# Start-up reordering: SBUF layout, first DMAs, token-row hand-off, and early weight splits for chunk 0

A Trainium2 kernel in raw Bass, reviewed for correctness before it was run.

## The reference

~~~python
import numpy as np
import jax
import jax.numpy as jnp
def _softmax(x, axis=-1):
    return jax.nn.softmax(x, axis=axis)
def _gelu(x):
    return jax.nn.gelu(x, approximate=True)
def _silu(x):
    return jax.nn.silu(x)
def _sigmoid(x):
    return jax.nn.sigmoid(x)
def _layernorm(x, axis=-1, eps=1e-05):
    m = jnp.mean(x, axis=axis, keepdims=True)
    v = jnp.var(x, axis=axis, keepdims=True)
    return (x - m) / jnp.sqrt(v + eps)
def _scatter_add(tgt, idx, src, axis=0):
    return tgt.at[idx].add(src)
def _segment_sum(src, seg, n):
    return jax.ops.segment_sum(src, seg, n)
kernel_name = 'mk_prb_d1_jaxref_r4_c24616'
def setup_inputs(seed: int=0):
    np.random.seed(seed)
    _w = jnp.asarray
    def _L0_attn_setup():
        import jax, jax.numpy as jnp
        import numpy as np
        from functools import partial
        B, T, C = (4, 512, 512)
        H = C
        LAYER_IDX, TOTAL_LAYERS = (12, 24)
        def wkv_v4(k, v, w, u):
            w_eff = -jnp.exp(w)
            kT = jnp.swapaxes(k, 0, 1)
            vT = jnp.swapaxes(v, 0, 1)
            Bn, Hn = (k.shape[0], k.shape[2])
            aa = jnp.zeros((Bn, Hn), k.dtype)
            bb = jnp.zeros((Bn, Hn), k.dtype)
            pp = jnp.full((Bn, Hn), -1e+38, k.dtype)
            def step(carry, kv_t):
                aa, bb, pp = carry
                kt, vt = kv_t
                ww = u + kt
                p = jnp.maximum(pp, ww)
                e1 = jnp.exp(pp - p)
                e2 = jnp.exp(ww - p)
                y = (e1 * aa + e2 * vt) / (e1 * bb + e2)
                ww2 = w_eff + pp
                p2 = jnp.maximum(ww2, kt)
                e1b = jnp.exp(ww2 - p2)
                e2b = jnp.exp(kt - p2)
                return ((e1b * aa + e2b * vt, e1b * bb + e2b, p2), y)
            _, yT = jax.lax.scan(step, (aa, bb, pp), (kT, vT))
            return jnp.swapaxes(yT, 0, 1)
        key = jax.random.key(seed)
        ks = jax.random.split(key, 8)
        x = jax.random.normal(ks[0], (B, T, C), dtype=jnp.float32)
        li, tl = (float(LAYER_IDX), float(TOTAL_LAYERS))
        ar_c = jnp.arange(C, dtype=jnp.float32)
        mu_k = (ar_c / C) ** (1.0 - li / tl)
        mu_r = mu_k / 2.0
        mu_v = mu_k + 0.3 * li / (tl - 1.0)
        ar_h = jnp.arange(H, dtype=jnp.float32)
        wkv_w = -5.0 + 8.0 * (ar_h / (H - 1)) ** (0.7 + 1.3 * li / (tl - 1.0))
        wkv_u = 0.5 * ((jnp.arange(1, H + 1) % 3).astype(jnp.float32) - 1.0) + jnp.log(0.3)
        s = 1.0 / np.sqrt(C)
        Wr = jax.random.normal(ks[1], (H, C), jnp.float32) * s
        Wk = jax.random.normal(ks[2], (H, C), jnp.float32) * s
        Wv = jax.random.normal(ks[3], (H, C), jnp.float32) * s
        Wo = jax.random.normal(ks[4], (C, H), jnp.float32) * s
        return {'x': x, 'mu_r': mu_r, 'mu_k': mu_k, 'mu_v': mu_v, 'wkv_w': wkv_w, 'wkv_u': wkv_u, 'Wr': Wr, 'Wk': Wk, 'Wv': Wv, 'Wo': Wo}
    _L0_attn_in = _L0_attn_setup()
    def _L0_ffn_setup():
        import jax, jax.numpy as jnp
        import numpy as np
        B, S, D, H = (4, 512, 512, 2048)
        def fwht(x):
            orig_shape = x.shape
            n = orig_shape[-1]
            x = x.reshape(-1, n)
            h = 1
            while h < n:
                xb = x.reshape(-1, n // (2 * h), 2, h)
                a = xb[:, :, 0, :]
                b = xb[:, :, 1, :]
                x = jnp.stack([a + b, a - b], axis=2).reshape(-1, n)
                h *= 2
            scale = jnp.asarray(1.0 / np.sqrt(n), dtype=x.dtype)
            return (x * scale).reshape(orig_shape)
        key = jax.random.key(seed)
        kx, k1, k2, k3 = jax.random.split(key, 4)
        x = jax.random.normal(kx, (B, S, D), dtype=jnp.float32)
        W1 = jax.random.normal(k1, (H, D), dtype=jnp.float32) * (1.0 / np.sqrt(D))
        W2 = jax.random.normal(k2, (D, H), dtype=jnp.float32) * (1.0 / np.sqrt(H))
        W3 = jax.random.normal(k3, (H, D), dtype=jnp.float32) * (1.0 / np.sqrt(D))
        return {'x': x, 'W1': W1, 'W2': W2, 'W3': W3}
    _L0_ffn_in = _L0_ffn_setup()
    _d = {'L0_attn_x': _L0_attn_in['x'], 'L0_attn_mu_r': _L0_attn_in['mu_r'], 'L0_attn_mu_k': _L0_attn_in['mu_k'], 'L0_attn_mu_v': _L0_attn_in['mu_v'], 'L0_attn_wkv_w': _L0_attn_in['wkv_w'], 'L0_attn_wkv_u': _L0_attn_in['wkv_u'], 'L0_attn_Wr': _L0_attn_in['Wr'], 'L0_attn_Wk': _L0_attn_in['Wk'], 'L0_attn_Wv': _L0_attn_in['Wv'], 'L0_attn_Wo': _L0_attn_in['Wo'], 'L0_ffn_W1': _L0_ffn_in['W1'], 'L0_ffn_W2': _L0_ffn_in['W2'], 'L0_ffn_W3': _L0_ffn_in['W3']}
    _x0 = _d['L0_attn_x']
    _d['L0_attn_x'] = jax.random.normal(jax.random.fold_in(jax.random.key(seed), 1), (4, 2048, 512), dtype=_x0.dtype)
    del _x0
    return _d
def reference(L0_attn_x, L0_attn_mu_r, L0_attn_mu_k, L0_attn_mu_v, L0_attn_wkv_w, L0_attn_wkv_u, L0_attn_Wr, L0_attn_Wk, L0_attn_Wv, L0_attn_Wo, L0_ffn_W1, L0_ffn_W2, L0_ffn_W3):
    def _L0_attn_ref(x, mu_r, mu_k, mu_v, wkv_w, wkv_u, Wr, Wk, Wv, Wo):
        import jax, jax.numpy as jnp
        import numpy as np
        from functools import partial
        B, T, C = (4, 512, 512)
        H = C
        LAYER_IDX, TOTAL_LAYERS = (12, 24)
        def wkv_v4(k, v, w, u):
            w_eff = -jnp.exp(w)
            kT = jnp.swapaxes(k, 0, 1)
            vT = jnp.swapaxes(v, 0, 1)
            Bn, Hn = (k.shape[0], k.shape[2])
            aa = jnp.zeros((Bn, Hn), k.dtype)
            bb = jnp.zeros((Bn, Hn), k.dtype)
            pp = jnp.full((Bn, Hn), -1e+38, k.dtype)
            def step(carry, kv_t):
                aa, bb, pp = carry
                kt, vt = kv_t
                ww = u + kt
                p = jnp.maximum(pp, ww)
                e1 = jnp.exp(pp - p)
                e2 = jnp.exp(ww - p)
                y = (e1 * aa + e2 * vt) / (e1 * bb + e2)
                ww2 = w_eff + pp
                p2 = jnp.maximum(ww2, kt)
                e1b = jnp.exp(ww2 - p2)
                e2b = jnp.exp(kt - p2)
                return ((e1b * aa + e2b * vt, e1b * bb + e2b, p2), y)
            _, yT = jax.lax.scan(step, (aa, bb, pp), (kT, vT))
            return jnp.swapaxes(yT, 0, 1)
        shifted = jnp.pad(x, ((0, 0), (1, 0), (0, 0)))[:, :-1]
        xr = mu_r * x + (1.0 - mu_r) * shifted
        xk = mu_k * x + (1.0 - mu_k) * shifted
        xv = mu_v * x + (1.0 - mu_v) * shifted
        r = jnp.einsum('btc,hc->bth', xr, Wr)
        k = jnp.einsum('btc,hc->bth', xk, Wk)
        v = jnp.einsum('btc,hc->bth', xv, Wv)
        wkv = wkv_v4(k, v, wkv_w, wkv_u)
        return jnp.einsum('bth,ch->btc', jax.nn.sigmoid(r) * wkv, Wo)
    def _L0_ffn_ref(x, W1, W2, W3):
        import jax, jax.numpy as jnp
        import numpy as np
        B, S, D, H = (4, 512, 512, 2048)
        def fwht(x):
            orig_shape = x.shape
            n = orig_shape[-1]
            x = x.reshape(-1, n)
            h = 1
            while h < n:
                xb = x.reshape(-1, n // (2 * h), 2, h)
                a = xb[:, :, 0, :]
                b = xb[:, :, 1, :]
                x = jnp.stack([a + b, a - b], axis=2).reshape(-1, n)
                h *= 2
            scale = jnp.asarray(1.0 / np.sqrt(n), dtype=x.dtype)
            return (x * scale).reshape(orig_shape)
        up_gate = jnp.einsum('bsd,hd->bsh', x, W1)
        up_lin = jnp.einsum('bsd,hd->bsh', x, W3)
        hidden = jax.nn.silu(up_gate) * up_lin
        hidden = fwht(hidden)
        out = jnp.einsum('bsh,dh->bsd', hidden, W2)
        return out
    x = L0_attn_x
    xn = _layernorm(x, axis=-1)
    x = x + _L0_attn_ref(xn, L0_attn_mu_r, L0_attn_mu_k, L0_attn_mu_v, L0_attn_wkv_w, L0_attn_wkv_u, L0_attn_Wr, L0_attn_Wk, L0_attn_Wv, L0_attn_Wo) + _L0_ffn_ref(xn, L0_ffn_W1, L0_ffn_W2, L0_ffn_W3)
    return x
_drawn_inputs = setup_inputs
def setup_inputs(seed=0):
    import zlib
    import numpy as np
    out = dict(_drawn_inputs(seed))
    spreads = {}
    factors = {'L0_attn_mu_r': 3.509, 'L0_attn_wkv_u': 64.0}
    for name, (base, spread) in spreads.items():
        noise = np.random.default_rng([zlib.crc32(name.encode()), seed]).standard_normal(out[name].shape)
        drawn = base * np.exp(spread * noise) if base else spread * noise
        out[name] = jnp.asarray(drawn.astype(out[name].dtype))
    for name, factor in factors.items():
        out[name] = (out[name] * factor).astype(out[name].dtype)
    return out
~~~

## The kernel before

This version passed the check below.

Parts that the change does not touch are left out, as marked.

~~~python
from contextlib import ExitStack
import concourse.bass as bass
import numpy as np
from concourse import mybir
B, T, C, H = 4, 2048, 512, 2048
P = 128
N = 512
CHUNKS = B * T // N
CHUNKS_PER_ROW = T // N
KT = C // P
TT = N // P
FT = H // P
EPS = 1e-5
START = -1e38
LAG = 2
RING = 4
W2_LOADS = 4
RAW = 4
MIX_AHEAD = 3
HID_SLOTS = 3
STATS_AT = 1
CENTRE_AT = 9
def unit_order():
    order = [(q, kt) for q in ("k", "v", "r") for kt in range(KT)]
    for j in range(FT):
        order += [("w1", j), ("w3", j)]
        if j >= LAG:
            order.append(("w2", j - LAG))
        c, behind = divmod(j - 5, 4)
        if behind == 0 and c >= 0:
            order.append(("wo", c))
    return order + [("w2", FT - 2), ("wo", KT - 1), ("w2", FT - 1)]
UNITS = unit_order()
UNIT_AT = {u: n for n, u in enumerate(UNITS)}
NU = len(UNITS)
RESIDENT = [u for u in UNITS if u[0] != "w2"][1::4]
RESIDENT_AT = {u: n for n, u in enumerate(RESIDENT)}
EARLY = RESIDENT[:4]
STREAMED = [u for u in UNITS if u not in RESIDENT_AT]
STREAMED_AT = {u: n for n, u in enumerate(STREAMED)}
TURNS = len(STREAMED) // RING
assert len(STREAMED) % RING == 0
SPLIT_AHEAD = 4
LO_BY_DVE = 14
BY_DVE, BY_POOL = UNITS[:LO_BY_DVE], UNITS[LO_BY_DVE:]
RAW_ORDER = [u for u in UNITS if u[0] != "w2"]
def in_slot(units, slot):
    return [u for u in units if u not in EARLY and UNIT_AT[u] % RING == slot]
def split_in_step(j):
    units = units_of_step(j + 1) if j else []
    soon = [u for u in units if UNIT_AT[u] - RING <= UNIT_AT[("w1", j)]]
    return soon, units[len(soon):]
def units_of_step(j):
    return [u for u in UNITS[12:] if (
        j == (u[1] if u[0] in ("w1", "w3") else min(u[1] + LAG, FT) if u[0] == "w2"
              else min(4 * u[1] + 5, FT)))]
def build(nc, x, x_t, w_units, vectors, hadamard, out):
    f32, f32r = mybir.dt.float32, mybir.dt.float32r
    ALU, ACT = mybir.AluOpType, mybir.ActivationFunctionType
    split = nc.dram_tensor("split_units", [NU, P, 2 * C], f32, kind="Internal").ap()
    token_rows = nc.dram_tensor("token_rows", [2, N], f32, kind="Internal").ap()
    half_turned = nc.dram_tensor("half_turned", [FT * P, C], f32, kind="Internal").ap()
    ctx = ExitStack()
    with ctx:
        def sb(name, shape, dt=f32, stack=ctx):
            return stack.enter_context(nc.sbuf_tensor(name, shape, dt))
        def sem(name):
            return ctx.enter_context(nc.semaphore(name))
        had = sb("had", [P, 2, P])
        vec = sb("vec", [P, 5, KT])
        one_less_mu = sb("one_less_mu", [P, 3, KT])
        decay = sb("decay", [P, KT])
        exp_w = sb("exp_w", [P, KT])
        keep = sb("keep", [P, CHUNKS + 1])
        keep3 = sb("keep3", [P, 3 * (CHUNKS + 1)])
        reset3 = sb("reset3", [P, 3 * (CHUNKS + 1)])
        half = sb("half", [P, TT])
        carry = sb("carry", [P, KT, 3])
        carry_kept = sb("carry_kept", [P, 3])
        stats = sb("stats", [P, TT, 6])
        mean_var = sb("mean_var", [P, TT, 2])
        var_eps = sb("var_eps", [P, TT])
        mean_rstd = sb("mean_rstd", [P, 2, TT])
        banks = [ctx.enter_context(nc.psum_tensor(f"bank{i}", [P, N], f32)) for i in range(4)]
        acc = [ctx.enter_context(nc.psum_tensor(f"acc{i}", [P, C], f32)) for i in range(TT)]
        xrow = sb("xrow", [P, TT, C])
        xt = sb("xt", [P, KT, N + 1])
        xs = sb("xs", [P, 2, KT, N], f32r)
        mixf = [sb(f"mixf{i}", [P, N]) for i in range(MIX_AHEAD)]
        mix = [sb(f"mix{i}", [P, 2, N], f32r) for i in range(MIX_AHEAD)]
        tok = mix[MIX_AHEAD - 1][:, :, :].bitcast(f32)
        kvr = sb("kvr", [P, 3, KT, N])
        hidf = [sb(f"hidf{i}", [P, N]) for i in range(HID_SLOTS - 1)]
        hid = [sb(f"hid{i}", [P, 2, N], f32r) for i in range(HID_SLOTS)]
        raw = [sb(f"raw{i}", [P, C]) for i in range(RAW)]
        ring = [sb(f"ring{i}", [P, 2, C], f32r) for i in range(RING)]
        res = sb("res", [P, TT, C])
        resident = [sb(f"resident{i}", [P, 2, C], f32r) for i in range(len(EARLY))]
        with ExitStack() as early:
            fly = [sb(f"fly{i}", [P, FT, C], f32, early) for i in range(2)]
        att = [sb(f"att{i}", [P, 2, N], f32r) for i in range(2)]
        tmp = [sb(f"tmp{i}", [P, N]) for i in range(7)]
        pab = sb("pab", [P, 3, N + 1])
        hidf.append(sb(f"hidf{HID_SLOTS - 1}", [P, N]))
        resident += [sb(f"resident{i}", [P, 2, C], f32r) for i in range(len(EARLY), len(RESIDENT))]
        per = {}
        def counted(name, n):
            s = sem(name)
            per[s.name] = n
            return s
        vec_loaded = sem("vec_loaded")
        had_loaded = sem("had_loaded")
        const_made = sem("const_made")
        decay_made = sem("decay_made")
        x0_loaded = [sem(f"x0_loaded{i}") for i in range(TT)]
        w2_loaded = [sem(f"w2_loaded{i}") for i in range(W2_LOADS)]
        raw_loaded = [sem(f"raw_loaded{i}") for i in range(RAW)]
        late_loaded = sem("late_loaded")
        unit_stored = [sem(f"unit_stored{i}") for i in range(RING)]
        x_loaded = counted("x_loaded", 16)
        xt_loaded = counted("xt_loaded", 16)
        tok_stored = counted("tok_stored", 16)
        tok_loaded = counted("tok_loaded", 16)
        res_loaded = counted("res_loaded", 16)
        out_stored = counted("out_stored", 16)
        slot_loaded = [counted(f"slot_loaded{i}", 16 * TURNS) for i in range(RING)]
        w2_psum = sem("w2_psum")
        w2_copied = sem("w2_copied")
        turned_stored = sem("turned_stored")
        turned_loaded = [sem(f"turned_loaded{i}") for i in range(W2_LOADS)]
        unit_hi = sem("unit_hi")
        lo_dve, lo_pool = sem("lo_dve"), sem("lo_pool")
# ... lines 133 to 155 left out
        vec_step = sem("vec_step")
        rstd_ready = counted("rstd_ready", 1)
        def wait(eng, s, t, k):
            value = t * per[s.name] + k
# ... lines 160 to 173 left out
        def place(unit):
            return resident[RESIDENT_AT[unit]] if unit in EARLY else ring[UNIT_AT[unit] % RING]
        def source(unit):
            return fly[1][:, unit[1], :] if unit[0] == "w2" else raw[RAW_ORDER.index(unit) % RAW][:, :]
        def wait_split(eng, unit):
            if unit in BY_POOL:
# ... lines 180 to 183 left out
        def _(sp):
            def rows(a, t):
                return a[bass.ds(t * N, N), :].rearrange("(t p) c -> p t c", p=P)
            def load_x(t):
                wait(sp, var_ready, t - 1, 1)
                sp.dma_start(xrow[:, :, :], x[bass.ds(t * N, N), :].rearrange("(p t) c -> p t c", t=TT))\
                    .then_inc(x_loaded, 16)
            def load_x_t(t):
                wait(sp, shift_ready, t, 1)
                sp.dma_start(xt[:, :, 1:N + 1], x_t[bass.ds(t * N, N), :].rearrange("(p k) n -> p k n", k=KT))\
                    .then_inc(xt_loaded, 16)
            def store_token_rows(t):
                wait(sp, rstd_ready, t, 1)
                sp.dma_start(token_rows.rearrange("a (p t) -> p a t", t=TT), mean_rstd[:, :, :])\
                    .then_inc(tok_stored, 16)
            def load_token_rows(t):
                wait(sp, tok_stored, t, 16)
                sp.dma_start(tok[:, :, :], token_rows.partition_broadcast(P)).then_inc(tok_loaded, 16)
            def load_residual(t):
                wait(sp, out_stored, t - 1, 16)
                sp.dma_start(res[:, :, :], rows(x, t)).then_inc(res_loaded, 16)
            def store(t):
                wait(sp, out_ready, t, TT)
                sp.dma_start(rows(out, t), res[:, :, :]).then_inc(out_stored, 16)
            def load_raw(m):
                if m >= RAW:
                    wait_split(sp, RAW_ORDER[m - RAW])
                name, i = RAW_ORDER[m]
                sp.dma_start(raw[m % RAW][:, :], w_units[name][i]).then_inc(raw_loaded[m % RAW], 16)
            def wait_stored(unit):
                slot = UNIT_AT[unit] % RING
                sp.wait_ge(unit_stored[slot], 16 * len(in_slot(UNITS[:UNIT_AT[unit] + 1], slot)))
            def store_half_turned():
                for i in range(W2_LOADS):
                    tiles = FT // W2_LOADS
                    sp.wait_ge(w2_copied, tiles * (i + 1))
                    sp.dma_start(half_turned[i * tiles * P:(i + 1) * tiles * P, :].rearrange("(j p) c -> p j c", p=P),
                                 fly[1][:, i * tiles:(i + 1) * tiles, :]).then_inc(turned_stored, 16)
            def load_half_turned():
                sp.wait_ge(w2_psum, FT)
                sp.wait_ge(turned_stored, 16 * W2_LOADS)
                by_row = half_turned.rearrange("(q l) c -> q l c", l=FT)
                for i in range(W2_LOADS):
                    tiles = slice(i * FT // W2_LOADS, (i + 1) * FT // W2_LOADS)
                    sp.dma_start(fly[0][:, tiles, :], by_row[:, tiles, :]).then_inc(turned_loaded[i], 16)
            def first_chunk():
                for n, unit in enumerate(UNITS):
                    wait_split(sp, unit)
                    if unit not in EARLY:
                        sp.dma_start(split[n].rearrange("p (a c) -> p a c", a=2),
                                     ring[n % RING][:, :, :].bitcast(f32)).then_inc(unit_stored[n % RING], 16)
                    if unit in RAW_ORDER and RAW_ORDER.index(unit) + RAW < len(RAW_ORDER):
                        load_raw(RAW_ORDER.index(unit) + RAW)
                    if unit == ("w1", 1):
                        load_x(1)
                    if unit == ("w1", 3):
                        load_x_t(1)
                    if unit == ("w1", 8):
                        store_token_rows(1)
                    if unit == ("w1", 9):
                        load_token_rows(1)
                    if unit == ("w1", 6):
                        load_residual(0)
            def chunk(t):
                second = isinstance(t, int) and t == 1
                for n, unit in enumerate(STREAMED):
                    if second and n < RING:
                        sp.wait_ge(unit_stored[n], 16 * len(in_slot(UNITS, n)))
                    if second:
                        wait_stored(unit)
                    if second and n < RING:
                        wait(sp, unit_done, 0, UNIT_AT[in_slot(UNITS, n)[-1]] + 1)
                    else:
                        wait(sp, unit_done, t, UNIT_AT[STREAMED[n - RING]] + 1 - (NU if n < RING else 0))
                    sp.dma_start(ring[n % RING][:, :, :].bitcast(f32),
                                 split[UNIT_AT[unit]].rearrange("p (a c) -> p a c", a=2))\
                        .then_inc(slot_loaded[n % RING], 16)
                    if second and n < len(RESIDENT) - len(EARLY):
                        late = RESIDENT[len(EARLY) + n]
                        wait_stored(late)
                        sp.dma_start(resident[len(EARLY) + n][:, :, :].bitcast(f32),
                                     split[UNIT_AT[late]].rearrange("p (a c) -> p a c", a=2))\
                            .then_inc(late_loaded, 16)
                    if n == 4 and not is_last(t):
                        load_x(t + 1)
                    if n == 13 and not is_last(t):
                        load_x_t(t + 1)
                    if n == 30 and not is_last(t):
                        store_token_rows(t + 1)
                    if n == 33 and not is_last(t):
                        load_token_rows(t + 1)
                    if n == 9:
                        store(t - 1)
                    if n == 20:
                        load_residual(t)
            for tt in range(TT):
                sp.dma_start(xrow[:, tt, :], x[0:N, :].rearrange("(p t) c -> p t c", t=TT)[:, tt, :])\
                    .then_inc(x0_loaded[tt], 16)
            sp.dma_start(vec[:, :, :], vectors).then_inc(vec_loaded, 16)
            sp.dma_start(xt[:, :, 1:N + 1], x_t[0:N, :].rearrange("(p k) n -> p k n", k=KT)).then_inc(xt_loaded, 16)
            sp.dma_start(had[:, :, :], hadamard).then_inc(had_loaded, 16)
            for i in range(W2_LOADS):
                tiles = slice(i * FT // W2_LOADS, (i + 1) * FT // W2_LOADS)
                sp.dma_start(fly[0][:, tiles, :],
                             w_units["w2"][tiles].rearrange("j p c -> p j c")).then_inc(w2_loaded[i], 16)
            for m in range(RAW):
                load_raw(m)
            store_half_turned()
            load_half_turned()
            first_chunk()
            chunk(1)
            with sp.Fori(2, CHUNKS - 1) as t:
                chunk(t)
            chunk(CHUNKS - 1)
            for tt in range(TT):
                wait(sp, out_ready, CHUNKS - 1, tt + 1)
                row = (CHUNKS - 1) * N + tt * P
                sp.dma_start(out[row:row + P, :], res[:, tt, :]).then_inc(out_stored, 16)
            wait(sp, out_stored, CHUNKS - 1, 16 * TT)
        @block.gpsimd
        def _(pool):
            def inverse_root(t):
                wait(pool, var_ready, t, 1)
                wait(pool, tok_stored, t - 1, 16)
                pool.tensor_tensor(mean_rstd[:, 1, :], var_eps[:, :], half[:, :], ALU.pow).then_inc(rstd_ready, 1)
            pool.wait_ge(const_made, 1)
            inverse_root(0)
            for i, unit in enumerate(BY_POOL):
                pool.wait_ge(unit_hi, UNIT_AT[unit] + 1)
                pool.tensor_tensor(place(unit)[:, 1, :], source(unit), place(unit)[:, 0, :].bitcast(f32),
# ... lines 314 to 319 left out
        def _(pe):
            def weights(t, unit):
# ... lines 322 to 324 left out
                if unit in RESIDENT_AT:
                    if isinstance(t, int) and t == 1 and unit not in EARLY:
                        pe.wait_ge(late_loaded, 16 * (len(RESIDENT) - len(EARLY)))
                    return resident[RESIDENT_AT[unit]]
                n = STREAMED_AT[unit]
                wait(pe, slot_loaded[n % RING], t - 1, 16 * (n // RING + 1))
                return ring[n % RING]
            def rkv_item(t, n):
                q, kt = divmod(n, KT)
                w = weights(t, UNITS[n])
                m_in = mix[n % MIX_AHEAD]
                wait(pe, mix_hi, t, n + 1)
                wait(pe, mix_lo, t, n + 1)
                for m in range(KT):
                    if kt == 0:
                        if q == 0 and m % 2 == 0:
                            wait(pe, hid_full, t - 1, FT - 1 + m // 2)
                        elif q:
                            wait(pe, kvr_ready, t, KT * (q - 1) + m + 1)
                    col = slice(m * P, (m + 1) * P)
                    pe.matmul(banks[m][:, :], w[:, 0, col], m_in[:, 0, :], start=kt == 0, stop=False)
                    pe.matmul(banks[m][:, :], w[:, 1, col], m_in[:, 0, :], start=False, stop=False)
                    last = pe.matmul(banks[m][:, :], w[:, 0, col], m_in[:, 1, :], start=False,
                                     stop=kt == KT - 1)
                    if m == KT - 1:
                        last.then_inc(unit_done, 1)
                    elif kt == KT - 1:
                        last.then_inc(rkv_bank, 1)
            def up(t, j):
                b = 2 * (j % 2)
                if j == 0:
                    wait(pe, kvr_ready, t, 10)
                    wait(pe, xs_hi, t, KT)
                    wait(pe, xs_lo, t, KT)
                elif j == 1:
                    wait(pe, kvr_ready, t, 12)
                else:
                    wait(pe, hid_full, t, j - 1)
                for n, name in enumerate(("w1", "w3")):
                    w = weights(t, (name, j))
                    for kt in range(KT):
                        col = slice(kt * P, (kt + 1) * P)
                        pe.matmul(banks[b + n][:, :], w[:, 0, col], xs[:, 0, kt, :], start=kt == 0, stop=False)
                        pe.matmul(banks[b + n][:, :], w[:, 1, col], xs[:, 0, kt, :], start=False, stop=False)
# ... lines 369 to 371 left out
            def down(t, unit, a, first=False, final=False):
                w = weights(t, unit)
                for tt in range(TT):
                    col = slice(tt * P, (tt + 1) * P)
                    if first and isinstance(t, int) and t == 0:
                        pe.wait_ge(w2_copied, 2 * FT - TT + tt + 1)
                    elif first:
                        wait(pe, out_ready, t - 1, tt + 1)
# ... lines 380 to 394 left out
            def turn_across_tiles():
                for j in range(FT):
                    pe.wait_ge(turned_loaded[j * W2_LOADS // FT], 16)
                    pe.wait_ge(w2_copied, FT + j + 1 - TT)
                    pe.matmul(acc[j % TT][:, :], had[:, 1, :], fly[0][:, j, :], start=True, stop=True)\
                        .then_inc(w2_psum, 1)
            def chunk(t):
                for n in range(12):
# ... lines 403 to 415 left out
            for j in range(FT):
                pe.wait_ge(w2_loaded[j * W2_LOADS // FT], 16)
                if j >= TT:
                    pe.wait_ge(w2_copied, j + 1 - TT)
                pe.matmul(acc[j % TT][:, :], had[:, 0, :], fly[0][:, j, :], start=True, stop=True).then_inc(w2_psum, 1)
            over_chunks(pe, chunk)
        @block.scalar
        def _(act):
            def mix_first(t, n):
                q, kt = divmod(n, KT)
                if n == 0:
                    wait(act, shift_ready, t, 1)
                if q == 0 and kt % 2 == 0:
                    wait(act, xt_ready, t, kt // 2 + 1)
                wait(act, mix_lo, t, n + 1 - MIX_AHEAD)
                act.activation(mixf[n % MIX_AHEAD][:, :], xt[:, kt, 0:N], ACT.Copy,
                               scale=one_less_mu[:, q, kt:kt + 1]).then_inc(mix_prev, 1)
            def mix_second(t, n):
                wait(act, mix_full, t, n + 1)
                wait_item(act, t, n - MIX_AHEAD)
                act.activation(mix[n % MIX_AHEAD][:, 0, :], mixf[n % MIX_AHEAD][:, :],
                               ACT.Copy).then_inc(mix_hi, 1)
            def evacuate(t, q):
                for m in range(KT):
# ... lines 440 to 445 left out
                    act.activation(kvr[:, q, m, :], banks[m][:, :], ACT.Tanh if q == 2 else ACT.Copy,
                                   scale=0.5 if q == 2 else 1.0).then_inc(kvr_ready, 1)
            def split_hi(unit):
                n = UNIT_AT[unit]
                if unit[0] == "w2":
                    act.wait_ge(w2_copied, FT + unit[1] + 1)
                else:
                    m = RAW_ORDER.index(unit)
                    act.wait_ge(raw_loaded[m % RAW], 16 * (m // RAW + 1))
                before = in_slot(UNITS[:n], n % RING)
                if unit not in EARLY and before:
                    act.wait_ge(unit_done, UNIT_AT[before[-1]] + 1)
                    act.wait_ge(unit_stored[n % RING], 16 * len(before))
                act.activation(place(unit)[:, 0, :], source(unit), ACT.Copy).then_inc(unit_hi, 1)
            def exponentials(t, c):
                for i, a in enumerate((0, 1, 4, 5)):
                    wait(act, exp_arg, t, 4 * c + i + 1)
                    act.activation(tmp[a][:, :], tmp[a][:, :], ACT.Exp).then_inc(wkv_exp, 1)
            def xs_first(kt):
                act.activation(xs[:, 0, kt, :], xt[:, kt, 1:N + 1], ACT.Copy).then_inc(xs_hi, 1)
            def chunk(t):
                first = isinstance(t, int) and t == 0
                if not first:
                    wait(act, unit_done, t, UNIT_AT[("w3", FT - 1)] + 1 - NU)
                    for kt in range(KT):
                        xs_first(kt)
                mix_first(t, MIX_AHEAD)
                for n in range(12):
                    if n % KT == KT - 1:
                        evacuate(t, n // KT)
                    if n + MIX_AHEAD < 12:
                        mix_second(t, n + MIX_AHEAD)
                    if n + MIX_AHEAD + 1 < 12:
                        mix_first(t, n + MIX_AHEAD + 1)
                    if first and n < 10:
                        split_hi(UNITS[n + SPLIT_AHEAD])
                if first:
                    for unit in units_of_step(1):
                        split_hi(unit)
                    act.wait_ge(turned_stored, 16 * W2_LOADS)
                    for i in range(FT):
                        act.wait_ge(w2_psum, FT + i + 1)
                        act.activation(fly[1][:, i, :], acc[i % TT][:, :], ACT.Copy).then_inc(w2_copied, 1)
                else:
                    exponentials(t, 0)
                for j in range(FT):
                    f = hidf[j % HID_SLOTS]
                    wait_unit(act, t, ("w1", j))
                    wait(act, hid_lo, t, j + 1 - HID_SLOTS)
                    act.activation(f[:, :], banks[2 * (j % 2)][:, :], ACT.Tanh, scale=0.5)\
                        .then_inc(gate_tanh, 1)
                    if first:
                        for unit in split_in_step(j)[0]:
                            split_hi(unit)
                        if j == 0:
                            exponentials(t, 0)
                    wait(act, hid_full, t, j + 1)
                    wait(act, unit_done, t, UNIT_AT[("w2", (j - HID_SLOTS) % FT)] + 1
                         - (NU if j < HID_SLOTS else 0))
                    act.activation(hid[j % HID_SLOTS][:, 0, :], f[:, :], ACT.Copy).then_inc(hid_hi, 1)
                    if first:
                        for unit in split_in_step(j)[1]:
                            split_hi(unit)
                    c, stage = divmod(j + 1, 4)
                    if stage == 0 and c < KT:
                        exponentials(t, c)
                    if stage == 3:
                        wait(act, att_full, t, c + 1)
                        wait(act, unit_done, t, UNIT_AT[("wo", (c - 2) % KT)] + 1 - (NU if c < 2 else 0))
                        act.activation(att[c % 2][:, 0, :], tmp[6][:, :], ACT.Copy).then_inc(att_hi, 1)
                if not is_last(t):
                    mix_first(t + 1, 0)
                    for n in range(MIX_AHEAD):
                        if n + 1 < MIX_AHEAD:
                            mix_first(t + 1, n + 1)
                        mix_second(t + 1, n)
            act.wait_ge(vec_loaded, 16)
            act.activation(exp_w[:, :], vec[:, 3, :], ACT.Exp).then_inc(decay_made, 1)
            act.wait_ge(decay_made, 1)
            act.activation(decay[:, :], exp_w[:, :], ACT.Copy, scale=-1.0).then_inc(decay_made, 1)
            act.wait_ge(const_made, 2)
            wait(act, rstd_ready, 0, 1)
            act.dma_start(token_rows.rearrange("a (p t) -> p a t", t=TT), mean_rstd[:, :, :])\
                .then_inc(tok_stored, 16)
            wait(act, tok_stored, 0, 16)
            act.dma_start(tok[:, :, :], token_rows.partition_broadcast(P)).then_inc(tok_loaded, 16)
            mix_first(0, 0)
            for j in range(FT):
                act.wait_ge(w2_psum, j + 1)
                act.activation(fly[1][:, j, :], acc[j % TT][:, :], ACT.Copy,
                               scale=0.5 / float(np.sqrt(H))).then_inc(w2_copied, 1)
                if j < MIX_AHEAD:
                    if j + 1 < MIX_AHEAD:
                        mix_first(0, j + 1)
                    mix_second(0, j)
                elif 4 <= j < 4 + KT:
                    xs_first(j - 4)
                elif 4 + KT <= j < 4 + KT + SPLIT_AHEAD:
                    split_hi(UNITS[j - 4 - KT])
            over_chunks(act, chunk)
        @block.vector
        def _(dve):
            steps = [0, 0]
            def step(ins):
                steps[0] += 1
                ins.then_inc(vec_step, 1)
                return steps[0]
            def wait_step(base, k):
                dve.wait_ge(vec_step, base + k)
            def token_stats(t, tt):
                if isinstance(t, int) and t == 0:
                    dve.wait_ge(x0_loaded[tt], 16)
                elif tt == 0:
                    wait(dve, x_loaded, t - 1, 16)
                return step(dve.bn_stats(stats[:, tt, :], xrow[:, tt, :]))
            def token_mean_var(tt):
                return step(dve.bn_aggr(mean_var[:, tt, :], stats[:, tt, :]))
            def add_eps(t, base, ready):
                wait_step(base, ready)
                wait(dve, tok_stored, t - 1, 16)
                copied = step(dve.tensor_copy(mean_rstd[:, 0, :], mean_var[:, :, 0]))
                wait_step(base, copied)
                dve.tensor_scalar(var_eps[:, :], mean_var[:, :, 1], EPS, None, ALU.add).then_inc(var_ready, 1)
            def centre(t, pair):
                if pair == 0:
                    wait(dve, xt_loaded, t, 16)
                    wait(dve, tok_loaded, t, 16)
                x2 = xt[:, 2 * pair:2 * pair + 2, 1:N + 1]
                return step(dve.tensor_tensor(x2, x2, tok[:, 0:1, :].broadcast_to([P, 2, N]), ALU.subtract))
            def scale(t, pair, base, centred):
                wait_step(base, centred)
                x2 = xt[:, 2 * pair:2 * pair + 2, 1:N + 1]
                dve.tensor_tensor(x2, x2, tok[:, 1:2, :].broadcast_to([P, 2, N]), ALU.mult).then_inc(xt_ready, 1)
            def mix_item(t, n):
                q, kt = divmod(n, KT)
                f = mixf[n % MIX_AHEAD]
                wait(dve, mix_prev, t, n + 1)
                dve.scalar_tensor_tensor(f[:, :], xt[:, kt, 1:N + 1], vec[:, q, kt:kt + 1], f[:, :],
                                         ALU.mult, ALU.add).then_inc(mix_full, 1)
            def mix_rest(t, n):
                f, m = mixf[n % MIX_AHEAD], mix[n % MIX_AHEAD]
                wait(dve, mix_hi, t, n + 1)
                dve.tensor_tensor(m[:, 1, :], f[:, :], m[:, 0, :].bitcast(f32), ALU.subtract)\
# ... lines 589 to 595 left out
            def xs_rest(t, kt):
                wait(dve, xs_hi, t, kt + 1)
                dve.tensor_tensor(xs[:, 1, kt, :], xt[:, kt, 1:N + 1],
                                  xs[:, 0, kt, :].bitcast(f32), ALU.subtract).then_inc(xs_lo, 1)
            def shift(t):
                dve.tensor_scalar(xt[:, :, 0:1], xt[:, :, N:N + 1],
                                  keep[:, bass.ds(t, 1)], None, ALU.mult).then_inc(shift_ready, 1)
            def wkv(t, base, c, stage, at):
                k, v, th = (kvr[:, q, c, :] for q in range(3))
                before = [pab[:, i, 0:N] for i in range(3)]
                after = [pab[:, i, 1:N + 1] for i in range(3)]
# ... lines 607 to 653 left out
            def att_rest(t, c):
                wait(dve, att_hi, t, c + 1)
                dve.tensor_tensor(att[c % 2][:, 1, :], tmp[6][:, :], att[c % 2][:, 0, :].bitcast(f32),
                                  ALU.subtract).then_inc(att_lo, 1)
            def split_lo(unit):
                dve.wait_ge(unit_hi, UNIT_AT[unit] + 1)
                dve.tensor_tensor(place(unit)[:, 1, :], source(unit), place(unit)[:, 0, :].bitcast(f32),
                                  ALU.subtract).then_inc(lo_dve, 1)
            def chunk(t):
# ... lines 663 to 668 left out
                mix_item(t, MIX_AHEAD)
                for n in range(MIX_AHEAD, 12):
                    if n + 1 < 12:
                        mix_item(t, n + 1)
# ... lines 673 to 676 left out
                    if first:
                        split_lo(UNITS[n + SPLIT_AHEAD - MIX_AHEAD])
                if first:
                    split_lo(UNITS[LO_BY_DVE - 1])
                    dve.wait_ge(w2_psum, 2 * FT)
                if not is_last(t):
                    wait(dve, mix_full, t, 12)
# ... lines 684 to 686 left out
                for j in range(FT):
                    f, h, b = hidf[j % HID_SLOTS], hid[j % HID_SLOTS], 2 * (j % 2)
                    wait(dve, gate_tanh, t, j + 1)
                    g = step(dve.scalar_tensor_tensor(f[:, :], f[:, :], 1.0, banks[b][:, :], ALU.add, ALU.mult))
# ... lines 691 to 712 left out
                if not is_last(t):
                    mix_items(t + 1, 0, MIX_AHEAD)
                wait(dve, res_loaded, t, 16)
                for tt in range(TT):
                    if tt < TT - 1:
                        wait(dve, acc_tile, t, tt + 1)
                    else:
                        wait(dve, unit_done, t, NU)
                    dve.tensor_tensor(res[:, tt, :], res[:, tt, :], acc[tt][:, :], ALU.add)\
                        .then_inc(out_ready, 1)
                if not is_last(t):
                    assert steps[0] == STEPS, steps
            dve.memset(half[:, :], -0.5).then_inc(const_made, 1)
            for table, value in ((keep, 1.0), (keep3, 1.0), (reset3, 0.0), (carry, 0.0)):
                at0 = step(dve.memset(table[:], value))
            wait_step(0, at0)
            rows = CHUNKS_PER_ROW
            step(dve.memset(keep[:, 0:CHUNKS + 1:rows], 0.0))
            step(dve.memset(keep3[:, :].rearrange("p (s a) -> p s a", a=3)[:, 0:CHUNKS + 1:rows, :], 0.0))
            step(dve.memset(reset3[:, :].rearrange("p (s a) -> p s a", a=3)[:, 0:CHUNKS + 1:rows, 0], START))
            step(dve.memset(carry[:, :, 0], START))
            for tt in range(TT):
                wait_step(0, token_stats(0, tt))
                done = token_mean_var(tt)
            add_eps(0, 0, done)
            dve.wait_ge(vec_loaded, 16)
            dve.tensor_scalar(one_less_mu[:, :, :], vec[:, 0:3, :], -1.0, 1.0, ALU.mult, ALU.add)\
                .then_inc(const_made, 1)
            dve.wait_ge(decay_made, 2)
            dve.memset(xt[:, :, 0], 0.0).then_inc(shift_ready, 1)
            for pair in range(2):
                scale(0, pair, 0, centre(0, pair))
            steps[1] = steps[0]
            mix_items(0, 0, MIX_AHEAD)
            for kt in range(KT):
                xs_rest(0, kt)
            for unit in UNITS[:SPLIT_AHEAD]:
                split_lo(unit)
            over_chunks(dve, chunk)
STEPS = 15 * KT + FT + 2 * TT + 3
def _square_units(w):
    return np.ascontiguousarray(w.T).reshape(KT, P, C)
def _up_units(w):
    return np.ascontiguousarray(w.reshape(P, FT, KT, P).transpose(1, 3, 2, 0)).reshape(FT, P, KT * P)
def kernel(L0_attn_x, L0_attn_mu_r, L0_attn_mu_k, L0_attn_mu_v, L0_attn_wkv_w, L0_attn_wkv_u,
           L0_attn_Wr, L0_attn_Wk, L0_attn_Wv, L0_attn_Wo, L0_ffn_W1, L0_ffn_W2, L0_ffn_W3):
    import concourse.bacc as bacc
    from concourse.bass_utils import run_bass_kernel_spmd
    weights = {
        "k": _square_units(np.asarray(L0_attn_Wk)), "v": _square_units(np.asarray(L0_attn_Wv)),
        "r": _square_units(np.asarray(L0_attn_Wr)), "wo": _square_units(np.asarray(L0_attn_Wo)),
        "w1": _up_units(np.asarray(L0_ffn_W1)), "w3": _up_units(np.asarray(L0_ffn_W3)),
        "w2": np.ascontiguousarray(np.asarray(L0_ffn_W2).T).reshape(FT, P, C),
    }
    vectors = np.stack([np.asarray(v).reshape(KT, P).T for v in
                        (L0_attn_mu_k, L0_attn_mu_v, L0_attn_mu_r, L0_attn_wkv_w, L0_attn_wkv_u)], axis=1)
    hadamard = [np.ones((1, 1), np.float32)]
    while len(hadamard[-1]) < P:
        hadamard.append(np.block([[hadamard[-1], hadamard[-1]], [hadamard[-1], -hadamard[-1]]]))
    across_tiles = np.kron(hadamard[int(np.log2(FT))], np.eye(P // FT))
    arrays = {
# ... lines 774 to 780 left out
    ap = {n: nc.dram_tensor(n, a.shape, mybir.dt.from_np(a.dtype), kind="ExternalInput").ap()
          for n, a in arrays.items()}
    out = nc.dram_tensor("out", (B * T, C), mybir.dt.float32, kind="ExternalOutput").ap()
# ... lines 784 to 787 left out
~~~

## The change

The change shortens the prologue before chunk 0. The sync queue now carries the token-statistics round trip and interleaves raw weight loads and half-turned stores and reloads with the first chunk's unit stores. ScalarE and VectorE split the first two weight units while that round trip is in flight, and the mix work and `xs` copies move later in the W2 copy loop. The two large `fly` buffers move to the front of SBUF, and a filler tensor keeps later buffers clear of their bytes.

~~~diff
--- before.py
+++ after.py
@@ -82,28 +82,29 @@
         var_eps = sb("var_eps", [P, TT])
         mean_rstd = sb("mean_rstd", [P, 2, TT])
         banks = [ctx.enter_context(nc.psum_tensor(f"bank{i}", [P, N], f32)) for i in range(4)]
         acc = [ctx.enter_context(nc.psum_tensor(f"acc{i}", [P, C], f32)) for i in range(TT)]
-        xrow = sb("xrow", [P, TT, C])
-        xt = sb("xt", [P, KT, N + 1])
-        xs = sb("xs", [P, 2, KT, N], f32r)
-        mixf = [sb(f"mixf{i}", [P, N]) for i in range(MIX_AHEAD)]
-        mix = [sb(f"mix{i}", [P, 2, N], f32r) for i in range(MIX_AHEAD)]
-        tok = mix[MIX_AHEAD - 1][:, :, :].bitcast(f32)
-        kvr = sb("kvr", [P, 3, KT, N])
-        hidf = [sb(f"hidf{i}", [P, N]) for i in range(HID_SLOTS - 1)]
-        hid = [sb(f"hid{i}", [P, 2, N], f32r) for i in range(HID_SLOTS)]
-        raw = [sb(f"raw{i}", [P, C]) for i in range(RAW)]
-        ring = [sb(f"ring{i}", [P, 2, C], f32r) for i in range(RING)]
-        res = sb("res", [P, TT, C])
-        resident = [sb(f"resident{i}", [P, 2, C], f32r) for i in range(len(EARLY))]
         with ExitStack() as early:
             fly = [sb(f"fly{i}", [P, FT, C], f32, early) for i in range(2)]
         att = [sb(f"att{i}", [P, 2, N], f32r) for i in range(2)]
         tmp = [sb(f"tmp{i}", [P, N]) for i in range(7)]
         pab = sb("pab", [P, 3, N + 1])
-        hidf.append(sb(f"hidf{HID_SLOTS - 1}", [P, N]))
-        resident += [sb(f"resident{i}", [P, 2, C], f32r) for i in range(len(EARLY), len(RESIDENT))]
+        hidf = [sb("hidf0", [P, N])]
+        resident = [sb(f"resident{i}", [P, 2, C], f32r) for i in range(len(EARLY), len(RESIDENT))]
+        sb("rest_of_fly", [P, C])
+        resident = [sb(f"resident{i}", [P, 2, C], f32r) for i in range(len(EARLY))] + resident
+        ring = [sb(f"ring{i}", [P, 2, C], f32r) for i in range(RING)]
+        xs = sb("xs", [P, 2, KT, N], f32r)
+        mix = [sb(f"mix{i}", [P, 2, N], f32r) for i in range(MIX_AHEAD)]
+        tok = mix[MIX_AHEAD - 1][:, :, :].bitcast(f32)
+        hid = [sb(f"hid{i}", [P, 2, N], f32r) for i in range(HID_SLOTS)]
+        hidf += [sb(f"hidf{i}", [P, N]) for i in range(1, HID_SLOTS)]
+        xrow = sb("xrow", [P, TT, C])
+        xt = sb("xt", [P, KT, N + 1])
+        mixf = [sb(f"mixf{i}", [P, N]) for i in range(MIX_AHEAD)]
+        kvr = sb("kvr", [P, 3, KT, N])
+        raw = [sb(f"raw{i}", [P, C]) for i in range(RAW)]
+        res = sb("res", [P, TT, C])
         per = {}
         def counted(name, n):
             s = sem(name)
             per[s.name] = n
@@ -212,29 +213,36 @@
                 sp.dma_start(raw[m % RAW][:, :], w_units[name][i]).then_inc(raw_loaded[m % RAW], 16)
             def wait_stored(unit):
                 slot = UNIT_AT[unit] % RING
                 sp.wait_ge(unit_stored[slot], 16 * len(in_slot(UNITS[:UNIT_AT[unit] + 1], slot)))
-            def store_half_turned():
-                for i in range(W2_LOADS):
-                    tiles = FT // W2_LOADS
-                    sp.wait_ge(w2_copied, tiles * (i + 1))
-                    sp.dma_start(half_turned[i * tiles * P:(i + 1) * tiles * P, :].rearrange("(j p) c -> p j c", p=P),
-                                 fly[1][:, i * tiles:(i + 1) * tiles, :]).then_inc(turned_stored, 16)
-            def load_half_turned():
-                sp.wait_ge(w2_psum, FT)
-                sp.wait_ge(turned_stored, 16 * W2_LOADS)
-                by_row = half_turned.rearrange("(q l) c -> q l c", l=FT)
-                for i in range(W2_LOADS):
-                    tiles = slice(i * FT // W2_LOADS, (i + 1) * FT // W2_LOADS)
-                    sp.dma_start(fly[0][:, tiles, :], by_row[:, tiles, :]).then_inc(turned_loaded[i], 16)
+            def load_w2(i):
+                tiles = slice(i * FT // W2_LOADS, (i + 1) * FT // W2_LOADS)
+                sp.dma_start(fly[0][:, tiles, :],
+                             w_units["w2"][tiles].rearrange("j p c -> p j c")).then_inc(w2_loaded[i], 16)
+            def store_half_turned(i):
+                tiles = FT // W2_LOADS
+                sp.wait_ge(w2_copied, tiles * (i + 1))
+                sp.dma_start(half_turned[i * tiles * P:(i + 1) * tiles * P, :].rearrange("(j p) c -> p j c", p=P),
+                             fly[1][:, i * tiles:(i + 1) * tiles, :]).then_inc(turned_stored, 16)
+            def load_half_turned(i):
+                if i == 0:
+                    sp.wait_ge(w2_psum, FT)
+                    sp.wait_ge(turned_stored, 16 * W2_LOADS)
+                tiles = slice(i * FT // W2_LOADS, (i + 1) * FT // W2_LOADS)
+                sp.dma_start(fly[0][:, tiles, :], half_turned.rearrange("(q l) c -> q l c", l=FT)[:, tiles, :])\
+                    .then_inc(turned_loaded[i], 16)
             def first_chunk():
                 for n, unit in enumerate(UNITS):
                     wait_split(sp, unit)
                     if unit not in EARLY:
                         sp.dma_start(split[n].rearrange("p (a c) -> p a c", a=2),
                                      ring[n % RING][:, :, :].bitcast(f32)).then_inc(unit_stored[n % RING], 16)
                     if unit in RAW_ORDER and RAW_ORDER.index(unit) + RAW < len(RAW_ORDER):
                         load_raw(RAW_ORDER.index(unit) + RAW)
+                    if n < W2_LOADS:
+                        store_half_turned(n)
+                    if W2_LOADS < n <= 2 * W2_LOADS:
+                        load_half_turned(n - W2_LOADS - 1)
                     if unit == ("w1", 1):
                         load_x(1)
                     if unit == ("w1", 3):
                         load_x_t(1)
@@ -281,16 +289,17 @@
                     .then_inc(x0_loaded[tt], 16)
             sp.dma_start(vec[:, :, :], vectors).then_inc(vec_loaded, 16)
             sp.dma_start(xt[:, :, 1:N + 1], x_t[0:N, :].rearrange("(p k) n -> p k n", k=KT)).then_inc(xt_loaded, 16)
             sp.dma_start(had[:, :, :], hadamard).then_inc(had_loaded, 16)
-            for i in range(W2_LOADS):
-                tiles = slice(i * FT // W2_LOADS, (i + 1) * FT // W2_LOADS)
-                sp.dma_start(fly[0][:, tiles, :],
-                             w_units["w2"][tiles].rearrange("j p c -> p j c")).then_inc(w2_loaded[i], 16)
-            for m in range(RAW):
+            for m in range(RAW // 2):
                 load_raw(m)
-            store_half_turned()
-            load_half_turned()
+            store_token_rows(0)
+            load_w2(0)
+            load_token_rows(0)
+            for m in range(RAW // 2, RAW):
+                load_raw(m)
+            for i in range(1, W2_LOADS):
+                load_w2(i)
             first_chunk()
             chunk(1)
             with sp.Fori(2, CHUNKS - 1) as t:
                 chunk(t)
@@ -523,26 +532,24 @@
             act.activation(exp_w[:, :], vec[:, 3, :], ACT.Exp).then_inc(decay_made, 1)
             act.wait_ge(decay_made, 1)
             act.activation(decay[:, :], exp_w[:, :], ACT.Copy, scale=-1.0).then_inc(decay_made, 1)
             act.wait_ge(const_made, 2)
-            wait(act, rstd_ready, 0, 1)
-            act.dma_start(token_rows.rearrange("a (p t) -> p a t", t=TT), mean_rstd[:, :, :])\
-                .then_inc(tok_stored, 16)
-            wait(act, tok_stored, 0, 16)
-            act.dma_start(tok[:, :, :], token_rows.partition_broadcast(P)).then_inc(tok_loaded, 16)
-            mix_first(0, 0)
+            for unit in UNITS[:2]:
+                split_hi(unit)
             for j in range(FT):
+                if j == 4:
+                    mix_first(0, 0)
                 act.wait_ge(w2_psum, j + 1)
                 act.activation(fly[1][:, j, :], acc[j % TT][:, :], ACT.Copy,
                                scale=0.5 / float(np.sqrt(H))).then_inc(w2_copied, 1)
-                if j < MIX_AHEAD:
-                    if j + 1 < MIX_AHEAD:
-                        mix_first(0, j + 1)
-                    mix_second(0, j)
-                elif 4 <= j < 4 + KT:
-                    xs_first(j - 4)
-                elif 4 + KT <= j < 4 + KT + SPLIT_AHEAD:
-                    split_hi(UNITS[j - 4 - KT])
+                if 4 <= j < 4 + MIX_AHEAD:
+                    if j - 3 < MIX_AHEAD:
+                        mix_first(0, j - 3)
+                    mix_second(0, j - 4)
+                elif 4 + MIX_AHEAD <= j < 2 + MIX_AHEAD + SPLIT_AHEAD:
+                    split_hi(UNITS[j - 2 - MIX_AHEAD])
+                elif 12 <= j:
+                    xs_first(j - 12)
             over_chunks(act, chunk)
         @block.vector
         def _(dve):
             steps = [0, 0]
@@ -739,16 +746,18 @@
             dve.tensor_scalar(one_less_mu[:, :, :], vec[:, 0:3, :], -1.0, 1.0, ALU.mult, ALU.add)\
                 .then_inc(const_made, 1)
             dve.wait_ge(decay_made, 2)
             dve.memset(xt[:, :, 0], 0.0).then_inc(shift_ready, 1)
+            for unit in UNITS[:2]:
+                split_lo(unit)
             for pair in range(2):
                 scale(0, pair, 0, centre(0, pair))
             steps[1] = steps[0]
             mix_items(0, 0, MIX_AHEAD)
+            for unit in UNITS[2:SPLIT_AHEAD]:
+                split_lo(unit)
             for kt in range(KT):
                 xs_rest(0, kt)
-            for unit in UNITS[:SPLIT_AHEAD]:
-                split_lo(unit)
             over_chunks(dve, chunk)
 STEPS = 15 * KT + FT + 2 * TT + 3
 def _square_units(w):
     return np.ascontiguousarray(w.T).reshape(KT, P, C)
~~~

## The check

The check is the build for the chip, then a run in the instruction-level simulator with its race detector on. The run must end, and the outputs must be finite and agree with the reference within bounds. The ways it can end:

A. it passes
B. a data race: two accesses to the same memory (SBUF, PSUM or DRAM) that nothing orders, a PSUM bank conflict among them
C. a semaphore race: a wait that different increments can meet, or an increment or clear that is not ordered with a wait and can change what the wait sees
D. deadlock or hang: instructions wait on each other for ever, whether the build finds the cycle, the simulator stops, or the run times out
E. NaN or inf turns up in an output or on the way
F. wrong values: finite, but they differ from the reference by more than the check allows
G. a read of memory that was never written or still holds another tile's data, or an access out of bounds
H. the build refuses the kernel: no space, an operand or instruction that the hardware rules do not allow, or a check of the builder such as low-precision accumulation
I. the chip stops the program with an error

## The review, before the run

**SBUF overlay (highest risk).** `fly` takes 2 × 32768 = 65536 bytes per partition and is released before its successors are allocated.
- The successors are `att` 8192, `tmp` 14336, `pab` 3·513·4 = 6156, `hidf0` 2048 and eight late residents 32768, a total of 63500. `rest_of_fly` adds 2048 and ends at 65548.
- The first live early buffer, `resident[0]`, therefore starts 12 bytes past `fly`. Alignment padding can only widen that margin.
- There are 48 non-W2 units, so `[1::4]` gives 12 residents: 4 early and 8 late. The list is rebuilt as early + late, so its indices hold.
- The total is about 208.8 kB with the small tensors, 12 bytes above the previous peak. The Trainium skill's SBUF page gives about 208 KiB usable (212992 bytes), so it fits.

**`hidf0` replaces `hidf2` in the overlay.** It covers tiles 14 and 15 of `fly[0]`, and its first write is now at j = 0 of chunk 0.
- In program order before that write, ScalarE runs `act.wait_ge(w2_psum, FT + i + 1)` up to 32. Every PE read of `fly[0]`, and the loads those reads waited on, is finished.
- `tmp`, `pab`, `att` and the late residents keep their old offsets relative to `fly` and their old waits.

**Token rows on SP.**
- `store_token_rows(0)` waits `rstd_ready` ≥ 1. That needs only the `x0` loads, the DVE statistics and Pool, none of which needs a later SP action.
- `load_token_rows(0)` waits `tok_stored` ≥ 16.
- `tok` aliases `mix[2]`. ScalarE first writes `mix[2]` in `mix_second(0,2)`, after `xt_ready` ≥ 2, which follows both `scale` reads of `tok`.
- The next token store follows `var_ready` of chunk 1. DVE reaches that after its own `tok_loaded` wait, so `token_rows` is not overwritten early.

**ScalarE against VectorE.**
- ScalarE order: hi 0, hi 1, copies 0–3, `mix_first(0)`, mix work at j = 4–6, hi 2 and 3 at j = 7 and 8, `xs_first` at j = 12–15.
- DVE order: lo 0, lo 1, centre and scale, three mix items, lo 2 and 3, `xs_rest`. The orders agree.
- The ranges are complete: `2 + MIX_AHEAD + SPLIT_AHEAD` = 9 gives units 2 and 3, and `j - 12` gives 0 to 3. Every mix item 0–2 is issued once.
- `unit_hi` still rises in unit order. `split_lo` adds no `vec_step`, so `STEPS` is unaffected.

**SP against the rest (deadlock).**
- Copies 0–3 need only `load_w2(0)`, issued before the `tok` load. Raw slots 2 and 3 and the other W2 loads follow without waiting on any W2 copy.
- In `first_chunk`, n = 0..3 wait on `lo_dve` 1..4 and then `w2_copied` 4, 8, 12, 16. ScalarE reaches copy 8 before hi 2, and all 16 copies precede its chunk 0.
- Unit stores and `load_raw(n + 4)` come before each `w2_copied` wait, so `split_hi(UNITS[4])` and later units find `unit_stored` and `raw_loaded`.
- Half-turned reloads sit at n = 5..8 and need splits only through unit 8. Those come from the rkv loop.
- The across-tile turn needs ScalarE copies that come after the whole rkv loop, so it cannot hold those splits back.

**Reuse of `fly` and `half_turned`.**
- The first reload waits `w2_psum` ≥ 16 and `turned_stored` ≥ 64. The other three follow in SP order.
- ScalarE's second write of `fly[1]` still waits `turned_stored` ≥ 64. That is the full count of four DMAs, so a partial sum cannot satisfy it.

**Semaphores.** Counts are unchanged. Only the issuing queue of one `tok_stored` and one `tok_loaded` increment moves. Raw slots are still refilled only after `wait_split`.

**Numerics and layout.** The arithmetic, scales and access patterns are the same. The f32r buffers now follow the 6156-byte `pab`, but the late residents already did, and one of them (`wo` 1) feeds the matmuls.

**Least trusted place:** the 12-byte margin after `rest_of_fly`, then the interleaving in `first_chunk`. Both close with the numbers above.

A 91%, B 3%, C 1%, D 2%, E 0.5%, F 1%, G 0.5%, H 1%, I 0%.

Forecast: A.

## The result

The version passed the check. It also gave the right result on a Trainium2 chip.

## Which parts matter

Each of these was run through the same check:

- the change without its part at lines 86 to 98 (from `xrow = sb("xrow", [P, TT, C])`) of the kernel before: was refused by the build ("ValueError: Tensor name 'hidf0' already used (TensorDebugInfo(tensor_name='hidf0', format='NC', shape=VecI64([128, 512]))) /   line 806, in kernel: build(nc, ap["x"], ap["x_t"], {n: ap[f"units_{n}"] for n in weights}, ap["vectors"], ap["hadamard"], out) /   line 104, in build: hidf = [sb("hidf0", [P, N])]")

## Why

The version passed the check and gave the right result on a chip. The reasons below come from reading the code. The one run with a part left out decides little. With the old declarations at lines 86 to 98 kept, the build stops at "Tensor name 'hidf0' already used". That shows the new declarations replace the old ones. It does not test the order, the 12-byte margin or the waits.

**SBUF overlay.** The two `fly` buffers take 65536 bytes per partition.
- The tensors allocated after their release (`att`, `tmp`, `pab`, `hidf0` and eight late residents) take 63500. `sb("rest_of_fly", [P, C])` brings the end to 65548, so `resident[0]` starts past `fly`.
- Without that line, the high half of `resident[0]` would start at 63500 (counted without alignment padding), inside tile 15 of `fly[1]` (63488 to 65536). ScalarE now writes that half, for unit ("k", 1), before the W2 copies. The copy with j = 15 would then overwrite most of it. Not run.

**Early reuse of `fly[0]`.** `hidf0` lies over tiles 14 and 15 of `fly[0]` and is written from j = 0.
- ScalarE first runs `act.wait_ge(w2_psum, FT + i + 1)` up to 32, so PE has finished with `fly[0]`.
- VectorE has `dve.wait_ge(w2_psum, 2 * FT)` before its step loop.

**ScalarE and VectorE order.** ScalarE issues `split_hi` for units 0 and 1 before the copy loop. VectorE issues `split_lo` for them before `centre` and `scale`.
- Suppose only the VectorE half had moved. ScalarE's `mix_first(0, 0)` waits on `xt_ready` and would stand before `split_hi`. VectorE's `split_lo` waits on `unit_hi` and stands before `scale`, which raises `xt_ready`. Each engine would wait for the other's later instruction. Not run.

**Token rows.** `store_token_rows(0)` waits `rstd_ready`, which follows both writes of `mean_rstd`. `load_token_rows(0)` waits for the full 16 of `tok_stored`.
- `tok` shares bytes with `mix[2]`. ScalarE first writes `mix[2]` in `mix_second(0, 2)`, after `xt_ready` reaches 2, and so after the `centre` and `scale` reads of `tok` for chunk 0.

**Half-turned stores and reloads.** On SP the stores come at n = 0 to 3 and the reloads at n = 5 to 8.
- Each store follows the `load_raw` of its trip and the unit store, where there is one (unit 1 is in `EARLY` and has none), so its wait on `w2_copied` holds back neither of that trip.
- ScalarE reaches copy 16 using raw slots 0 to 3 and the W2 loads, all issued before `first_chunk()`.
- ScalarE's `act.wait_ge(turned_stored, 16 * W2_LOADS)` stands after the splits of UNITS[4] to UNITS[15] and before that of UNITS[16], ("w1", 2). If a store stood behind SP's `wait_split` of UNITS[16], SP would wait for a split that ScalarE issues after its own wait on that store. That is a cycle. Not run.
- Four DMAs share `turned_stored`. The Trainium skill's page "DMA: Bandwidth & Descriptors" says a smaller count on a shared semaphore can be met before a given transfer has landed. Both waits ask for the full 64.

**Not settled.** The place of `turn_across_tiles` in the PE chunk is left out above. That it follows the k, v and r items is inferred from the earlier version passing. No time was shown, so any gain in speed is unknown.

## On a chip

A simulator pass by itself leaves open whether the new interleaving of DMAs and engines holds under real DMA timing. Here the version also gave the right result on a Trainium2 chip, which is one reported outcome. Nothing shown covers repeated runs or speed.

## The review in hindsight

The forecast was right. Two steps decided it.
- The byte count of the overlay placed the end of `rest_of_fly` "at 65548", 12 bytes past `fly`.
- The engine orders were set side by side: ScalarE with hi 0 and 1 before the copies, VectorE with lo 0 and 1 before centring, and SP with `load_raw(n + 4)` "before each `w2_copied` wait". That closed the deadlock suspicion.

The review also checked that `turned_stored` is awaited at its full count, which is the place where spread-out stores could have been counted too early.

One remark is loose. It says that "one of them (`wo` 1) feeds the matmuls". In fact every late resident does, since `weights` returns `resident[RESIDENT_AT[unit]]` for each of them. This strengthens the point about offsets after `pab` and changes nothing in the conclusion.

The review says the across-tile turn "cannot hold those splits back" without noting that the call site is left out above. The conclusion also needs the PE order to be unchanged from a version that passed.

## What to carry to other kernels

When buffers are moved around a region that is released and reused, add up the bytes of the successors and compare them with the region. Then check the first write of every buffer that now lies over it. When work is moved earlier on one engine, put the program orders of all engines that wait on it side by side and look for a wait that precedes its own cause. Where several DMAs that nothing orders among themselves raise one semaphore, check that each wait asks for the full sum of all that can be in flight by then. The Trainium skill's DMA page says that an intermediate value does not tell which bytes have landed, and advises one semaphore per in-flight slot.
